# A change to a kernel

A Trainium2 kernel in Tile for eight cores. Each change is traced through the code before it is run; then its result is given, and at the end why.

## The inputs

From the reference program:

~~~python
kernel_name = 'mk_audio_tower_d1_tok_audfeat512_r4_a30714'
~~~

The reference program's inputs, by name, type and shape, before any split over the cores:

~~~text
x: bfloat16 [64, 375, 128]
L0_tok_W: bfloat16 [128, 2048]
L0_tok_b: bfloat16 [128]
L0_attn_w_qkv: bfloat16 [128, 384]
L0_attn_w_out: bfloat16 [128, 128]
L0_attn_b_out: bfloat16 [128]
L0_ffn_w1: bfloat16 [64, 128, 256]
L0_ffn_b1: bfloat16 [64, 256]
L0_ffn_w2: bfloat16 [64, 256, 128]
L0_ffn_b2: bfloat16 [64, 128]
L0_ffn_router_w: bfloat16 [128, 64]
L0_ffn_router_b: bfloat16 [64]
~~~

## The kernel

This version passes the check below.

~~~python
import numpy as np
import ml_dtypes
from concourse import mybir
BF = mybir.dt.bfloat16
F32 = mybir.dt.float32
AF = mybir.ActivationFunctionType
OP = mybir.AluOpType
AX = mybir.AxisListType
NP = 4
NT = 46
TOK = 368
E = 64
H = 256
D = 128
def input_shard_spec():
    return {"x": (("core_a", "core_b", "hbm"), None, None)}
def _consts():
    bf = ml_dtypes.bfloat16
    ident = np.eye(128, dtype=np.float32)
    kmask = np.zeros((128, 8, NT), np.float32)
    for h in range(8):
        kmask[16 * h:16 * h + 16, h, :] = 0.25
    vmask = np.zeros((128, 34), np.float32)
    vmask[0:46, 0:16] = 1.0
    vmask[46:92, 16:32] = 1.0
    vmask[0:46, 32] = 1.0
    vmask[46:92, 33] = 1.0
    allc = np.concatenate([ident, kmask.reshape(128, -1), vmask], axis=1)
    return allc.astype(bf)
def kernel(tc, ins, outs):
    nc = tc.nc
    x, out = ins["x"], outs[0]
    ctab = nc.inline_tensor(_consts(), name="ctab")
    NC_ = 128 + 8 * NT + 34
    NPB = 4
    ET = mybir.EngineType
    GT = 184
    CE = 16
    dcomb = [nc.dram_tensor(f"dcomb{g}", [E, GT], BF) for g in range(2)]
    with tc.sbuf_pool(name="big", bufs=1) as big, tc.sbuf_pool(name="wk", bufs=2) as wk, \
            tc.manual_schedule(engines={ET.PE, ET.Activation, ET.DVE, ET.Pool}):
        cst = big.tile([128, NC_], BF, name="cst")
        ident = cst[:, 0:128]
        kmask = cst[:, 128:128 + 8 * NT]
        vmask = cst[:, 128 + 8 * NT:NC_]
        X = big.tile([96, NP, 8, 128], BF, name="X")
        xT = [big.tile([128, 1032], BF, name=f"xT{j}") for j in range(NP)]
        xTv = [t[:, 0:1024].rearrange("d (r s m) -> d r s m", r=8, s=2) for t in xT]
        xf = x[:, :, :].flatten().rearrange("(r d) -> r d", d=128)
        Wsb = big.tile([128, 2048], BF, name="Wsb")
        wqkv = big.tile([128, 384], BF, name="wqkv")
        wout = big.tile([128, 128], BF, name="wout")
        brow = big.tile([1, 2, 128], BF, name="brow")
        rw = big.tile([128, E], BF, name="rw")
        rbrow = big.tile([1, E], BF, name="rbrow")
        rlast = big.tile([1, E], BF, name="rlast")
        b2sb = big.tile([E, D], BF, name="b2sb")
        w1 = big.tile([128, E, H], BF, name="w1")
        w2 = big.tile([128, E, 2, D], BF, name="w2")
        w1d, w2d, b1d = ins["L0_ffn_w1"], ins["L0_ffn_w2"], ins["L0_ffn_b1"]
        def xrows(b, n):
            return xf[375 * b:375 * b + n, :].rearrange("(m r) d -> m (r d)", r=8)
        def load_x1(s, j):
            nc.sync.dma_start(out=X[48 * s:48 * s + 48, j].rearrange("m r d -> m (r d)"), in_=xrows(2 * j + s, 384))
        wz = big.tile([128, 512], BF, name="wz")
        nc.vector.memset(wz[:], 0.0)
        nc.vector.memset(X[64:96, 3, :, :], 0.0)
        nc.scalar.dma_start(out=cst[:, 0:128], in_=ctab[:, 0:128])
        nc.scalar.dma_start(out=Wsb[:, 0:1024], in_=ins["L0_tok_W"][:, 0:1024])
        nc.scalar.dma_start(out=Wsb[:, 1024:2048], in_=ins["L0_tok_W"][:, 1024:2048])
        nc.scalar.dma_start(out=cst[:, 128:NC_], in_=ctab[:, 128:NC_])
        for j in range(3):
            load_x1(0, j)
            load_x1(1, j)
        load_x1(0, 3)
        nc.sync.dma_start(out=X[48:80, 3].rearrange("m r d -> m (r d)"), in_=xrows(7, 256))
        nc.sync.dma_start(out=X[80:94, 3].rearrange("m r d -> m (r d)"),
                          in_=xf[2625 + 256:2625 + 368, :].rearrange("(m r) d -> m (r d)", r=8))
        nc.sync.dma_start(out=X[94:95, 3, 0:7].rearrange("m r d -> m (r d)"),
                          in_=xf[2625 + 368:3000, :].rearrange("(m r) d -> m (r d)", r=7))
        nc.gpsimd.dma_start(out=brow[:, 0], in_=ins["L0_tok_b"][:].unsqueeze(0))
        nc.gpsimd.dma_start(out=brow[:, 1], in_=ins["L0_attn_b_out"][:].unsqueeze(0))
        nc.gpsimd.dma_start(out=rlast[:], in_=ins["L0_ffn_router_w"][127:128, :])
        nc.gpsimd.dma_start(out=rbrow[:], in_=ins["L0_ffn_router_b"][:].unsqueeze(0))
        nc.gpsimd.dma_start(out=wqkv[:], in_=ins["L0_attn_w_qkv"][:, :])
        nc.gpsimd.dma_start(out=rw[:], in_=ins["L0_ffn_router_w"][:, :])
        nc.gpsimd.dma_start(out=wout[:], in_=ins["L0_attn_w_out"][:, :])
        nc.gpsimd.dma_start(out=b2sb[:], in_=ins["L0_ffn_b2"][:, :])
        lrow = []
        for k in range(NPB):
            lr = wk.tile([1, 8, H], BF, name="lr", tag="cb", bufs=6)
            nc.sync.dma_start(out=lr[:], in_=ins["L0_ffn_w1"][8 * k:8 * k + 8, 127:128, :].rearrange("e d h -> d e h"))
            lrow.append(lr)
        nc.sync.dma_start(out=w1[127:128, :, :], in_=b1d[:, :].unsqueeze(0))
        lbs = {}
        NS = 4
        def load_w1r(k, eng):
            sl = slice(8 * k, 8 * k + 8)
            eng.dma_start(out=w1[0:112, sl], in_=w1d[sl, 0:112, :].rearrange("e d h -> d e h"))
            eng.dma_start(out=w1[112:127, sl], in_=w1d[sl, 112:127, :].rearrange("e d h -> d e h"))
        def load_lb(k, eng):
            lbs[k] = wk.tile([128, 8, H], BF, name="lb", bufs=4)
            eng.dma_start(out=lbs[k][:], in_=w1d[8 * k:8 * k + 8, 127:128, :].rearrange("e d h -> d e h").to_broadcast([128, 8, H]))
        def load_w1(k, eng):
            load_w1r(k, eng)
            if k >= NPB:
                load_lb(k, eng)
        def load_w2(k, eng):
            sl = slice(8 * k, 8 * k + 8)
            eng.dma_start(out=w2[:, sl], in_=w2d[sl].rearrange("e (p c) d -> p e c d", c=2))
        for k in range(NPB):
            lbs[k] = wk.tile([128, 8, H], BF, name="lb", bufs=4)
        for k in range(NS):
            load_w1(k, nc.sync)
            load_w2(k, nc.sync)
        nc.scalar.preload_act_table_set("natural_log_exp_and_others")
        ones = big.tile([1, 128], BF, name="ones")
        nc.vector.memset(ones[:], 1.0)
        x2 = [big.tile([128, 2, 128], BF, name=f"x2_{g}") for g in range(2)]
        eps = big.tile([128, 1], F32, name="eps")
        nc.vector.memset(eps[:], 1e-5)
        mhalf = big.tile([128, 2], F32, name="mhalf")
        nc.vector.memset(mhalf[:], -0.5)
        for j in range(NP):
            nc.vector.memset(xT[j][:, 0:1024].rearrange("d (a m) -> d a m", m=64)[:, :, 48:64], 0.0)
            nc.vector.memset(xT[j][:, 1024:1032], 0.0)
        for g in range(2):
            nc.vector.memset(x2[g][:, :, 127:128], 1.0)
        Vbd = [big.tile([92, 2, 2, 4, 34], BF, name=f"Vbd{g}") for g in range(2)]
        rwp = big.tile([128, E], BF, name="rwp")
        x2T = [big.tile([128, 2, 2, NT], BF, name=f"x2T{g}") for g in range(2)]
        hb = [big.tile([128, 2, 128], BF, name=f"hb{g}") for g in range(2)]
        WT = big.tile([128, 16, 128], BF, name="WT")
        combT = [big.tile([E, 2, 2 * NT], BF, name=f"combT{g}") for g in range(2)]
        ysb = [big.tile([128, GT], BF, name=f"ysb{g}") for g in range(2)]
        osb = [big.tile([92, 2 * D], BF, name=f"osb{g}") for g in range(2)]
        every = [big.tile([92, 8, 2 * D], BF, name=f"every{g}") for g in range(2)]
        nsub = [0]
        def w1_sub(n=1):
            for _ in range(n):
                i = nsub[0]
                if i >= 16:
                    return
                sl = slice(4 * i, 4 * i + 4)
                eng = nc.vector if i >= 12 else nc.gpsimd
                eng.tensor_tensor(w1[0:127, sl], w1[0:127, sl], lbs[i // 2][0:127, 4 * (i % 2):4 * (i % 2) + 4],
                                  op=OP.subtract)
                nsub[0] += 1
        with tc.psum_pool(name="ph", bufs=1) as ph:
            hpt = [ph.tile([128, 512], F32, name=f"hps{g}") for g in range(2)]
            hps = [hpt[j // 2][:, 128 * (j % 2):128 * (j % 2) + 128] for j in range(NP)]
            y = hpt[0][:].rearrange("p (g t) -> p g t", g=2)[:, :, 0:GT]
            T = [dict(), dict()]
            wt = [None]
            def warm(n, w=128):
                for _ in range(n):
                    nc.tensor.matmul(wt[0][:, 0:w], wz[:, 0:128], wz[:, 0:w], start=True, stop=True,
                                     skip_group_check=True)
            pools = [None, None]
            def ptile(g, shape, dt=F32):
                return pools[g].tile(shape, dt, name="p", tag="p")
            def stats(g, nm):
                mv = wk.tile([128, 2, 2], F32, name=nm + "v", bufs=2)
                st = wk.tile([128, 2, 6], F32, name=nm + "s", bufs=2)
                for a in range(2):
                    nc.vector.bn_stats(st[:, a], hps[2 * g + a])
                for a in range(2):
                    nc.vector.bn_aggr(mv[:, a], st[:, a])
                T[g]["mv"] = mv
            def rstd(g, nm):
                r1 = wk.tile([128, 2], F32, name=nm + "m", bufs=2)
                nc.scalar.activation(r1[:], T[g]["mv"][:, :, 1], AF.Ln, bias=eps[:])
                r2 = wk.tile([128, 2], F32, name=nm + "e", bufs=2)
                nc.scalar.activation(r2[:], r1[:], AF.Exp, scale=-0.5)
                T[g]["rs"] = r2
            def rstd_pool(g, nm):
                r1 = wk.tile([128, 2], F32, name=nm + "m", bufs=2)
                nc.gpsimd.tensor_scalar(r1[:], T[g]["mv"][:, :, 1], 1e-5, None, op0=OP.add)
                r2 = wk.tile([128, 2], F32, name=nm + "e", bufs=2)
                nc.gpsimd.tensor_tensor(r2[:], r1[:], mhalf[:], op=OP.pow)
                T[g]["rs"] = r2
            def xpose_w(i):
                pt = ptile(0, [128, 4, 128], BF)
                Wv = Wsb[:].rearrange("e (d p) -> e p d", p=16)
                for q in range(4):
                    nc.tensor.transpose(pt[:, q], Wv[:, 4 * i + q, :], ident[:, :])
                if i % 2 == 1:
                    nc.scalar.copy(WT[:, 4 * i:4 * i + 4], pt[:])
                else:
                    nc.vector.tensor_copy(WT[:, 4 * i:4 * i + 4], pt[:])
            def warm_p(n):
                t = ptile(1, [128, 512])
                for _ in range(n):
                    nc.tensor.matmul(t[:, 0:128], wz[:, 0:128], wz[:, 0:128], start=True, stop=True)
            def s_x(j):
                g = j // 2
                pt = ptile(g, [128, 8, 96], BF)
                for r in range(8):
                    nc.tensor.transpose(pt[:, r], X[:, j, r, :], ident[0:96, 0:96])
                pv = pt[:].rearrange("d r (s m) -> d r s m", s=2)
                if j == 0:
                    nc.vector.tensor_copy(xTv[j][:, :, :, 0:48], pv)
                else:
                    nc.scalar.copy(xTv[j][:, :, :, 0:48], pv)
                nc.vector.memset(xTv[j][:, 7, :, 46:47], 0.0)
            def s_patch(j):
                if True:
                    nc.tensor.matmul(hps[j], ones[:], brow[:, 0], start=(j % 2 == 0), stop=False, skip_group_check=True)
                    for p in range(16):
                        o = 128 * (p % 8) + p // 8
                        nc.tensor.matmul(hps[j], xT[j][:, o:o + 128], WT[:, p], start=False, stop=(p == 15),
                                         skip_group_check=True)
            def s_ln1(g):
                stats(g, "a")
            def s_rs1(g):
                rstd(g, "a")
            def s_nb(g):
                nb = wk.tile([128, 1], F32, name="nb", bufs=4)
                nc.vector.scalar_tensor_tensor(nb[:], T[g]["mv"][:, 1, 0:1], -1.0, T[g]["rs"][:, 1:2], op0=OP.mult, op1=OP.mult)
                T[g]["nb"] = nb
            def norm(g, out0, out1, w):
                s_nb(g)
                nc.vector.tensor_scalar(out0, hps[2 * g][:, 0:w], T[g]["mv"][:, 0, 0:1], T[g]["rs"][:, 0:1],
                                        op0=OP.subtract, op1=OP.mult)
                nc.scalar.activation(out1, hps[2 * g + 1][:, 0:w], AF.Identity, scale=T[g]["rs"][:, 1:2], bias=T[g]["nb"][:])
            def s_st(g, a):
                if a == 0:
                    T[g]["mv"] = wk.tile([128, 2, 2], F32, name="av", bufs=2)
                    T[g]["st"] = wk.tile([128, 2, 6], F32, name="as", bufs=2)
                nc.vector.bn_stats(T[g]["st"][:, a], hps[2 * g + a])
            def s_ag(g):
                for a in range(2):
                    nc.vector.bn_aggr(T[g]["mv"][:, a], T[g]["st"][:, a])
            def s_hn(g):
                hn = wk.tile([128, 2, 128], BF, name="hn", bufs=2)
                norm(g, hn[:, 0], hn[:, 1], 128)
                T[g]["hn"] = hn
            def s_hnT(g):
                pt = ptile(g, [128, 2, 128], BF)
                for a in range(2):
                    nc.tensor.transpose(pt[:, a], T[g]["hn"][:, a], ident[:, :])
                hnT = wk.tile([128, 4, 64], BF, name="hnT", bufs=2)
                nc.scalar.copy(hnT[:].rearrange("p s n -> p (s n)"), pt[:].rearrange("p a n -> p (a n)"))
                T[g]["hnT"] = hnT
            def s_qk(g):
                hf = T[g]["hnT"][:].rearrange("p s n -> p (s n)")
                pq = ptile(g, [128, 2, 256])
                nc.tensor.matmul(pq[:, 1], wqkv[:, 128:256], hf, start=True, stop=True)
                nc.tensor.matmul(pq[:, 0], wqkv[:, 0:128], hf, start=True, stop=True)
                kT = wk.tile([128, 4, 64], BF, name="kT", bufs=2)
                nc.scalar.copy(kT[:].rearrange("p s n -> p (s n)"), pq[:, 1])
                qT = wk.tile([128, 4, 64], BF, name="qT", bufs=2)
                nc.scalar.copy(qT[:].rearrange("p s n -> p (s n)"), pq[:, 0])
                T[g].update(kT=kT, qT=qT)
            def s_hnd(g):
                hnd = wk.tile([128, 4, 2, NT], BF, name="hnd", bufs=2)
                nc.vector.tensor_copy(hnd[:], T[g]["hnT"][:, :, 0:NT].unsqueeze(2).to_broadcast([128, 4, 2, NT]))
                T[g]["hnd"] = hnd
            def s_kbd(g, a):
                if a == 0:
                    T[g]["Kbd"] = [None, None]
                Kbd = wk.tile([128, 2, 8, NT], BF, name="Kbd", bufs=4)
                nc.vector.tensor_tensor(
                    Kbd[:],
                    T[g]["kT"][:, 2 * a:2 * a + 2, 0:NT].unsqueeze(2).to_broadcast([128, 2, 8, NT]),
                    kmask.rearrange("p (h k) -> p h k", h=8).unsqueeze(1).to_broadcast([128, 2, 8, NT]), op=OP.mult)
                T[g]["Kbd"][a] = Kbd
            def s_S(g, a):
                ps = ptile(g, [128, 8, NT])
                for s in range(2):
                    nc.tensor.matmul(ps[64 * s:64 * s + 64].rearrange("p h k -> p (h k)"),
                                     T[g]["qT"][:, 2 * a + s], T[g]["Kbd"][a][:, s].rearrange("p h k -> p (h k)"),
                                     start=True, stop=True)
                T[g]["ps", a] = ps
            def s_mx(g, a):
                mx = wk.tile([128, 8], F32, name="mx", bufs=4)
                nc.vector.tensor_reduce(mx[:], T[g]["ps", a][:], op=OP.max, axis=AX.X)
                T[g]["mx", a] = mx
            def s_sub(g, a):
                sx = wk.tile([128, 8, NT], F32, name="sx", bufs=4)
                nc.vector.tensor_tensor(sx[:], T[g]["ps", a][:], T[g]["mx", a][:].unsqueeze(2).to_broadcast([128, 8, NT]),
                                        op=OP.subtract)
                T[g]["sx", a] = sx
            def s_V(g):
                pv = ptile(g, [92, 4, 128])
                for s in range(4):
                    nc.tensor.matmul(pv[:, s], T[g]["hnd"][:, s].rearrange("p a n -> p (a n)"), wqkv[:, 256:384],
                                     start=True, stop=True, skip_group_check=True)
                T[g]["pv"] = pv
            def s_Vm(g):
                pv = T[g]["pv"]
                nc.vector.tensor_tensor(
                    Vbd[g][:, :, :, :, 0:32].rearrange("p a s g c -> p (a s g) c"),
                    pv[:].rearrange("p s (g c) -> p (s g) c", c=32),
                    vmask[0:92, 0:32].unsqueeze(1).to_broadcast([92, 16, 32]), op=OP.mult)
            def s_exp(g, a):
                P = wk.tile([128, 8 * NT], BF, name="P", bufs=4)
                nc.scalar.activation(P[:], T[g]["sx", a][:].rearrange("p h k -> p (h k)"), AF.Exp)
                T[g]["P", a] = P
            def s_PT(g, a, eng):
                if a == 0:
                    T[g]["PT"] = wk.tile([92, 2, 4, 128], BF, name="PT", bufs=2)
                pp = ptile(g, [92, 4, 128], BF)
                for q in range(4):
                    nc.tensor.transpose(pp[:, q], T[g]["P", a][:, 92 * q:92 * q + 92], ident[:, :])
                if eng == "a":
                    nc.scalar.copy(T[g]["PT"][:, a], pp[:])
                else:
                    nc.vector.tensor_copy(T[g]["PT"][:, a], pp[:])
            def s_PV(g):
                po = ptile(g, [128, 2, 4, 34])
                for a in range(2):
                    for s in range(2):
                        for q in range(4):
                            nc.tensor.matmul(po[64 * s:64 * s + 64, a, q], T[g]["PT"][:, a, q, 64 * s:64 * s + 64],
                                             Vbd[g][:, a, s, q], start=True, stop=True, skip_group_check=True)
                ri = wk.tile([128, 8, 2], F32, name="ri", bufs=2)
                pog = po[:].rearrange("p a q c -> p (a q) c")
                nc.vector.reciprocal(ri[:], pog[:, :, 32:34])
                on = wk.tile([128, 2, 128], BF, name="on", bufs=2)
                nc.vector.tensor_tensor(
                    on[:].rearrange("p a (q b c) -> p (a q) b c", q=4, b=2),
                    pog[:, :, 0:32].rearrange("p g (b c) -> p g b c", b=2),
                    ri[:].unsqueeze(3).to_broadcast([128, 8, 2, 16]), op=OP.mult)
                T[g]["on"] = on
            def s_oT(g):
                pt = ptile(g, [128, 2, 128], BF)
                for a in range(2):
                    nc.tensor.transpose(pt[:, a], T[g]["on"][:, a], ident[:, :])
                oT = wk.tile([128, 2, 128], BF, name="oT", bufs=2)
                nc.scalar.copy(oT[:], pt[:])
                T[g]["oT"] = oT
            def s_bo(g):
                for a in range(2):
                    nc.tensor.matmul(hps[2 * g + a], ones[:], brow[:, 1], start=False, stop=False, skip_group_check=True)
            def s_out(g):
                for a in range(2):
                    nc.tensor.matmul(hps[2 * g + a], T[g]["oT"][:, a], wout[:], start=False, stop=True,
                                     skip_group_check=True)
            def s_ln2(g):
                stats(g, "b")
            def s_rs2(g):
                rstd(g, "b")
            def s_x2(g):
                norm(g, x2[g][:, 0, 0:127], x2[g][:, 1, 0:127], 127)
            def s_x2T(g):
                pt = ptile(g, [128, 2, 2, 64], BF)
                for a in range(2):
                    nc.tensor.transpose(pt[:, a].rearrange("p s n -> p (s n)"), x2[g][:, a], ident[:, :])
                nc.vector.tensor_copy(x2T[g][:], pt[:, :, :, 0:NT])
                nc.scalar.copy(hb[g][:], hpt[g][:, 0:256].rearrange("p (a d) -> p a d", a=2))
            def s_logit(g):
                pl = ptile(g, [92, 2, E])
                for a in range(2):
                    nc.tensor.matmul(pl[:, a], x2T[g][:, a].rearrange("p s n -> p (s n)"), rwp[:], start=True, stop=True,
                                     skip_group_check=True)
                nm = wk.tile([92, 2], F32, name="nm", bufs=2)
                nc.vector.tensor_reduce(nm[:], pl[:], op=OP.max, axis=AX.X, negate=True)
                nl = wk.tile([92, 2, E], F32, name="nl", bufs=2)
                nc.vector.tensor_scalar(nl[:], pl[:], -1.0, None, op0=OP.mult)
                T[g].update(nl=nl, pl=pl, nm=nm)
            def s_e1(g):
                e1 = wk.tile([92, 2, E], F32, name="e1", bufs=2)
                sm = wk.tile([92, 2], F32, name="sm", bufs=2)
                for a in range(2):
                    nc.scalar.activation(e1[:, a], T[g]["pl"][:, a], AF.Exp, bias=T[g]["nm"][:, a:a + 1],
                                         accum_out=sm[:, a:a + 1])
                T[g].update(e1=e1, sm=sm)
            def s_th1(g):
                nh = wk.tile([92, 2], F32, name="nh", bufs=1)
                nc.vector.tensor_scalar(nh[:], T[g]["nm"][:], 0.5, None, op0=OP.mult)
                th = wk.tile([92, 2, E], F32, name="th", bufs=2)
                for a in range(2):
                    nc.scalar.activation(th[:, a], T[g]["pl"][:, a], AF.Tanh, bias=nh[:, a:a + 1], scale=0.5)
                T[g]["th"] = th
            def s_th2(g, nm):
                th = T[g]["th"]
                nc.vector.tensor_scalar(th[:], th[:], -1.0, 1.0, op0=OP.mult, op1=OP.add)
                re = wk.tile([92, 2, E], F32, name="re", bufs=2)
                nc.vector.reciprocal(re[:], th[:])
                ex = wk.tile([92, 2, E], F32, name=nm, bufs=2)
                nc.vector.tensor_scalar(ex[:], re[:], 2.0, -1.0, op0=OP.mult, op1=OP.add)
                T[g][nm] = ex
            def s_th3(g):
                sm = wk.tile([92, 2], F32, name="sm", bufs=2)
                nc.vector.tensor_reduce(sm[:], T[g]["e1"][:], op=OP.add, axis=AX.X)
                r1 = wk.tile([92, 2], F32, name="r1", bufs=2)
                nc.vector.reciprocal(r1[:], sm[:])
                nc.vector.tensor_scalar(r1[:], r1[:], 0.5, None, op0=OP.mult)
                r2 = wk.tile([92, 2], F32, name="r2", bufs=2)
                nc.vector.tensor_scalar(r2[:], r1[:], -1.0, None, op0=OP.mult)
                th = wk.tile([92, 2, E], F32, name="th", bufs=2)
                for a in range(2):
                    nc.scalar.activation(th[:, a], T[g]["e1"][:, a], AF.Tanh, scale=r1[:, a:a + 1], bias=r2[:, a:a + 1])
                T[g]["th"] = th
            def s_top(g, rnd):
                nl = T[g]["nl"]
                m8 = wk.tile([92, 2, 8], F32, name="m8", bufs=4)
                for a in range(2):
                    nc.vector.max(m8[:, a], nl[:, a])
                if rnd == 2:
                    nc.vector.memset(m8[:, :, 6:8], 3.0e38)
                for a in range(2):
                    nc.vector.match_replace(nl[:, a], m8[:, a], nl[:, a], -3.0e38)
            def s_top0(g):
                s_top(g, 0)
            def s_r(g):
                r1 = wk.tile([92, 2], F32, name="r1", bufs=2)
                nc.vector.reciprocal(r1[:], T[g]["sm"][:])
                r2 = wk.tile([92, 2], F32, name="r2", bufs=2)
                nc.vector.tensor_scalar(r2[:], r1[:], -1.0, None, op0=OP.mult)
                T[g].update(r1=r1, r2=r2)
            def s_z(g):
                r1, r2 = T[g]["r1"], T[g]["r2"]
                z = wk.tile([92, 2, E], F32, name="z", bufs=2)
                for a in range(2):
                    nc.scalar.activation(z[:, a], T[g]["e1"][:, a], AF.Exp, scale=r1[:, a:a + 1], bias=r2[:, a:a + 1])
                T[g]["z"] = z
            def s_top1(g):
                s_top(g, 1)
            def s_top2(g):
                s_top(g, 2)
            def s_comb(g):
                cw = wk.tile([92, 2, E], F32, name="cw", bufs=2)
                cs = wk.tile([92, 2], F32, name="cs", bufs=2)
                for a in range(2):
                    nc.vector.scalar_tensor_tensor(cw[:, a], T[g]["nl"][:, a], -1.0e38, T[g]["z"][:, a], op0=OP.is_gt,
                                                   op1=OP.mult, accum_out=cs[:, a:a + 1])
                rc = wk.tile([92, 2], F32, name="rc", bufs=2)
                nc.vector.reciprocal(rc[:], cs[:])
                cmb = wk.tile([92, 2, E], BF, name="cmb", bufs=2)
                nc.vector.tensor_tensor(cmb[:], cw[:], rc[:].unsqueeze(2).to_broadcast([92, 2, E]), op=OP.mult)
                T[g]["cmb"] = cmb
            def s_combT(g):
                pc = ptile(1, [E, 2, 92], BF)
                for a in range(2):
                    nc.tensor.transpose(pc[:, a], T[g]["cmb"][:, a], ident[0:92, 0:92])
                nc.vector.tensor_copy(combT[g][:], pc[:])
                nc.sync.dma_start(out=dcomb[g][:, :], in_=combT[g][:].rearrange("e a t -> e (a t)"))
            cbs = {}
            def s_cb(g, lo, hi):
                cb = wk.tile([128, CE, GT], BF, name="cb", tag="cb", bufs=6)
                nc.sync.dma_start(out=cb[:, 0:hi - lo], in_=dcomb[g][lo:hi, :].unsqueeze(0).to_broadcast([128, hi - lo, GT]))
                for e in range(lo, hi):
                    cbs[(g, e)] = (cb, e - lo)
            def s_y0(g):
                yg = y[:, g]
                nc.tensor.matmul(yg, b2sb[:], combT[g][:].rearrange("e a t -> e (a t)"), start=(g == 0), stop=False,
                                 skip_group_check=True)
                iv = ident.rearrange("p (s n) -> p s n", s=2)[:, :, 0:NT]
                for a in range(2):
                    nc.tensor.matmul(y[:, g, 92 * a:92 * a + 92], hb[g][:, a], iv, start=False, stop=False,
                                     skip_group_check=True)
            stages = [s_patch, s_ln1, s_rs1, s_hn, s_hnT, s_qk, s_kbd, s_S, s_V, s_exp, s_PT, s_PV, s_oT, s_out,
                      s_ln2, s_rs2, s_x2, s_x2T, s_logit, s_top0, s_z, s_top1, s_top2, s_comb]
            with tc.psum_pool(name="pB", bufs=2) as pB:
                pools[1] = pB
                with tc.psum_pool(name="pA", bufs=3) as pA, tc.psum_pool(name="pW", bufs=1) as pW:
                    wt[0] = pW.tile([128, 512], F32, name="wt")
                    pools[0] = pA
                    for k in range(NPB):
                        nc.gpsimd.partition_broadcast(lbs[k][:].rearrange("p e h -> p (e h)"),
                                                      lrow[k][:].rearrange("p e h -> p (e h)"))
                    warm(5, 512)
                    s_x(0)
                    warm(2, 512)
                    s_x(1)
                    warm(2, 512)
                    xpose_w(0)
                    xpose_w(1)
                    xpose_w(2)
                    xpose_w(3)
                    nc.vector.tensor_copy(
                        Vbd[0][:, :, :, :, 32:34].rearrange("p a s g c -> p (a s g) c"),
                        vmask[0:92, 32:34].unsqueeze(1).to_broadcast([92, 16, 2]))
                    nc.vector.tensor_copy(
                        Vbd[1][:, :, :, :, 32:34].rearrange("p a s g c -> p (a s g) c"),
                        vmask[0:92, 32:34].unsqueeze(1).to_broadcast([92, 16, 2]))
                    pr = ptile(0, [128, E])
                    nc.tensor.matmul(pr[:], ones[:], rlast[:], start=True, stop=True)
                    nc.vector.tensor_tensor(rwp[:], rw[:], pr[:], op=OP.subtract)
                    nc.sync.dma_start(out=rwp[127:128, :], in_=rbrow[:])
                    s_x(2)
                    s_x(3)
                    load_w1(4, nc.sync)
                    load_w2(4, nc.sync)
                    load_w1r(5, nc.sync)
                    w1_sub(10)
                    for j in range(NP):
                        s_patch(j)
                    s_ln1(0)
                    s_rs1(0)
                    s_hn(0)
                    s_st(1, 0)
                    s_hnT(0)
                    warm(6)
                    s_st(1, 1)
                    s_ag(1)
                    s_hnd(0)
                    s_qk(0)
                    warm(10)
                    s_rs1(1)
                    s_kbd(0, 0)
                    s_kbd(0, 1)
                    s_S(0, 0)
                    s_S(0, 1)
                    s_hn(1)
                    s_mx(0, 0)
                    s_V(0)
                    s_hnT(1)
                    s_sub(0, 0)
                    s_mx(0, 1)
                    s_exp(0, 0)
                    s_bo(0)
                    s_qk(1)
                    warm(6)
                    s_sub(0, 1)
                    s_Vm(0)
                    s_PT(0, 0, "v")
                    warm(6)
                    s_exp(0, 1)
                    s_PT(0, 1, "v")
                    warm(6)
                    s_hnd(1)
                    s_kbd(1, 0)
                    s_PV(0)
                    warm(4)
                    s_kbd(1, 1)
                    s_S(1, 0)
                    s_oT(0)
                    warm(5)
                    s_mx(1, 0)
                    s_out(0)
                    s_bo(1)
                    s_ln2(0)
                    s_rs2(0)
                    s_sub(1, 0)
                    s_S(1, 1)
                    warm(16)
                    s_x2(0)
                    s_mx(1, 1)
                    s_x2T(0)
                    warm(4)
                    s_exp(1, 0)
                    s_sub(1, 1)
                    s_logit(0)
                    warm(5)
                    s_e1(0)
                    s_exp(1, 1)
                    s_r(0)
                    s_top0(0)
                    s_z(0)
                    s_top1(0)
                    s_top2(0)
                    s_comb(0)
                with tc.psum_pool(name="pf", bufs=2) as pf:
                    Bst = [lambda: (s_V(1), s_Vm(1)), lambda: s_PT(1, 0, "a"), lambda: s_PT(1, 1, "v"), lambda: s_PV(1), lambda: s_oT(1),
                           lambda: s_out(1), lambda: (s_ln2(1), rstd_pool(1, "b")), lambda: s_x2(1), lambda: s_x2T(1),
                           lambda: s_logit(1), lambda: (s_th1(1), s_top0(1)), lambda: s_th2(1, "e1"), lambda: s_th3(1),
                           lambda: s_top1(1), lambda: s_th2(1, "z"), lambda: s_top2(1), lambda: s_comb(1), lambda: s_combT(1)]
                    items = [(g, i) for g in range(2) for i in range(E // 2)]
                    NI = len(items)
                    NPE = 4
                    G = {}
                    G2 = {}
                    CP = {}
                    mp = [0]
                    qp = [0]
                    def mult(n):
                        g, i = items[n]
                        if n < NPE:
                            cbe = CP.pop(n)[:]
                        else:
                            cb, o = cbs[(g, 2 * i)]
                            cbe = cb[:, o:o + 2].rearrange("p e t -> p (e t)")
                        g2 = wk.tile([128, 2, 2 * GT], BF, name="g2", bufs=4)
                        nc.vector.tensor_tensor(g2[:], G.pop(n)[:], cbe.unsqueeze(1).to_broadcast([128, 2, 2 * GT]), op=OP.mult)
                        G2[n] = g2
                    def cpm(n):
                        g, i = items[n]
                        cp = ptile(1, [128, 2 * GT])
                        for q in range(2):
                            nc.tensor.matmul(cp[:, GT * q:GT * q + GT], ident[0:E, 2 * i + q:2 * i + q + 1].to_broadcast([E, 128]),
                                             combT[g][:].rearrange("e a t -> e (a t)"), start=True, stop=True,
                                             skip_group_check=True)
                        CP[n] = cp
                    def mm1(n):
                        g, i = items[n]
                        hh = pf.tile([128, 2, 512], F32, name="hh")
                        for q in range(2):
                            for c in range(2):
                                nc.tensor.matmul(hh[:, c, GT * q:GT * q + GT],
                                                 w1[:, 2 * i + q, :].rearrange("d (p c) -> d c p", c=2)[:, c],
                                                 x2T[g][:].rearrange("p a s n -> p (a s n)"), start=True, stop=True,
                                                 skip_group_check=True)
                        gt = wk.tile([128, 2, 2 * GT], BF, name="g", bufs=6)
                        nc.scalar.activation(gt[:], hh[:, :, 0:2 * GT], AF.Gelu)
                        G[n] = gt
                    def mm2(n):
                        g, i = items[n]
                        g2 = G2.pop(n)
                        if i == 0:
                            s_y0(g)
                        for q in range(2):
                            for c in range(2):
                                nc.tensor.matmul(y[:, g], w2[:, 2 * i + q, c], g2[:, c, GT * q:GT * q + GT], start=False,
                                                 stop=(i == E // 2 - 1 and q == 1 and c == 1), skip_group_check=True)
                    def fin1(g):
                        nc.scalar.copy(ysb[g][:], y[:, g])
                    def fin2(g):
                        po = ptile(1, [92, 2, D], BF)
                        for k in range(2):
                            nc.tensor.transpose(po[:, k], ysb[g][:].rearrange("d (i k) -> d k i", k=2)[:, k], ident[:, :])
                        nc.vector.tensor_copy(osb[g][:], po[:].rearrange("p k d -> p (k d)"))
                    for n in range(NI + 8):
                        if n >= 2 and n % 4 != 3 and Bst:
                            Bst.pop(0)()
                        if n < NI:
                            mm1(n)
                        if n == 1:
                            warm_p(12)
                            s_combT(0)
                        while mp[0] <= min(n - 1, NI - 1):
                            m = mp[0]
                            if m < NPE:
                                cpm(m)
                            mult(m)
                            mp[0] += 1
                        while qp[0] <= min(n - (2 if n < 6 or n >= NI else 3), NI - 1):
                            mm2(qp[0])
                            if qp[0] == 31:
                                fin1(0)
                            if qp[0] == 33:
                                fin2(0)
                            qp[0] += 1
                        if n == 1:
                            load_lb(5, nc.sync)
                            s_cb(0, 2 * NPE, 16)
                            s_cb(0, 16, 32)
                            load_w2(5, nc.sync)
                            s_cb(0, 32, 48)
                            load_w1(6, nc.sync)
                            s_cb(0, 48, 56)
                            load_w1(7, nc.sync)
                            load_w2(6, nc.sync)
                            s_cb(0, 56, 64)
                            load_w2(7, nc.sync)
                            w1_sub(2)
                        elif n in (19, 20, 23, 25):
                            w1_sub(1)
                        if n > 1 and not Bst and (1, 0) not in cbs:
                            for k in range(4):
                                s_cb(1, CE * k, CE * k + CE)
                        if mp[0] == NI and qp[0] == NI:
                            break
                    fin1(1)
                    fin2(1)
        ov = out[:, :, :].flatten().rearrange("(r g i f) -> g i r f", r=8, g=2, f=2 * D) if len(out.shape) == 3 else \
            out[:, :].flatten().rearrange("(r g i f) -> g i r f", r=8, g=2, f=2 * D)
        with tc.collective(replica_groups=[list(range(8))], shared_outs=[every[0][:], every[1][:]], sems=2) as cc:
            for g in range(2):
                sem = cc.sems[g]
                inc = cc.remote_dma_broadcast_einops(every[g][:], osb[g][:], remote_sem=sem, repeat="R p f -> S p R f")
                cc.wait_inc(sem, inc, acquire=[every[g][:]])
        for g in range(2):
            nc.sync.dma_start(out=ov[g], in_=every[g][:])
~~~

## The check

Each version is built for the chip and then run in the instruction-level simulator with its race detector on. The run must end, and the outputs must be finite and agree with the reference within bounds. A version can fail by a data race, a semaphore race, a deadlock, NaN or inf, wrong values, a read of memory that it has not written, or a refusal by the build. The simulator fills memory that was never written with NaN and refuses most reads of bytes that still belong to an earlier tile. Tile gives a tile its slot at its first write; tiles of one tag take their slots in the order in which the code first writes them, while other ready work may be reordered; a deadlock over slots is found when the kernel is built. The race detector takes semaphore waits and drains, with what follows from them, as order. Queue order serves between TensorE's matmuls and transposes, except in the row-tile case below; on another engine it does not order a compute instruction's write after an earlier compute instruction's read, whatever the distance. It also counts as data races, when nothing orders them, two engines on one PSUM bank and 32-partition quadrant, reads included; two matmuls from different row tiles of one tiling mode into one bank and quadrant; and two Pool instructions in which different Q7 cores both read or both write the same 16 partitions, the cores being counted from each operand's start partition. A wait on an engine's compute instruction covers its earlier compute instructions. Most reads of SBUF or PSUM bytes last written under another tensor's name are refused, padding included.

## Change 1, to the kernel above

~~~diff
--- before.py
+++ after.py
@@ -65,33 +65,26 @@
         wz = big.tile([128, 512], BF, name="wz")
         nc.vector.memset(wz[:], 0.0)
         nc.vector.memset(X[64:96, 3, :, :], 0.0)
+        lrow = w2[0:1, 32:64].rearrange("p e c d -> p (e c d)")
+        nc.gpsimd.dma_start(out=lrow.rearrange("p (e h) -> p e h", h=H), in_=w1d[0:32, 127:128, :].rearrange("e d h -> d e h"))
         nc.scalar.dma_start(out=cst[:, 0:128], in_=ctab[:, 0:128])
         nc.scalar.dma_start(out=Wsb[:, 0:1024], in_=ins["L0_tok_W"][:, 0:1024])
-        nc.scalar.dma_start(out=Wsb[:, 1024:2048], in_=ins["L0_tok_W"][:, 1024:2048])
+        nc.scalar.dma_start(out=brow[:, 0], in_=ins["L0_tok_b"][:].unsqueeze(0))
         nc.scalar.dma_start(out=cst[:, 128:NC_], in_=ctab[:, 128:NC_])
-        for j in range(3):
-            load_x1(0, j)
-            load_x1(1, j)
+        nc.scalar.dma_start(out=wqkv[:], in_=ins["L0_attn_w_qkv"][:, :])
+        load_x1(0, 0)
+        nc.sync.dma_start(out=Wsb[:, 1024:2048], in_=ins["L0_tok_W"][:, 1024:2048])
+        load_x1(1, 0)
+        load_x1(0, 1)
+        load_x1(1, 1)
+        load_x1(0, 2)
+        load_x1(1, 2)
         load_x1(0, 3)
         nc.sync.dma_start(out=X[48:80, 3].rearrange("m r d -> m (r d)"), in_=xrows(7, 256))
         nc.sync.dma_start(out=X[80:94, 3].rearrange("m r d -> m (r d)"),
                           in_=xf[2625 + 256:2625 + 368, :].rearrange("(m r) d -> m (r d)", r=8))
         nc.sync.dma_start(out=X[94:95, 3, 0:7].rearrange("m r d -> m (r d)"),
                           in_=xf[2625 + 368:3000, :].rearrange("(m r) d -> m (r d)", r=7))
-        nc.gpsimd.dma_start(out=brow[:, 0], in_=ins["L0_tok_b"][:].unsqueeze(0))
-        nc.gpsimd.dma_start(out=brow[:, 1], in_=ins["L0_attn_b_out"][:].unsqueeze(0))
-        nc.gpsimd.dma_start(out=rlast[:], in_=ins["L0_ffn_router_w"][127:128, :])
-        nc.gpsimd.dma_start(out=rbrow[:], in_=ins["L0_ffn_router_b"][:].unsqueeze(0))
-        nc.gpsimd.dma_start(out=wqkv[:], in_=ins["L0_attn_w_qkv"][:, :])
-        nc.gpsimd.dma_start(out=rw[:], in_=ins["L0_ffn_router_w"][:, :])
-        nc.gpsimd.dma_start(out=wout[:], in_=ins["L0_attn_w_out"][:, :])
-        nc.gpsimd.dma_start(out=b2sb[:], in_=ins["L0_ffn_b2"][:, :])
-        lrow = []
-        for k in range(NPB):
-            lr = wk.tile([1, 8, H], BF, name="lr", tag="cb", bufs=6)
-            nc.sync.dma_start(out=lr[:], in_=ins["L0_ffn_w1"][8 * k:8 * k + 8, 127:128, :].rearrange("e d h -> d e h"))
-            lrow.append(lr)
-        nc.sync.dma_start(out=w1[127:128, :, :], in_=b1d[:, :].unsqueeze(0))
         lbs = {}
         NS = 4
         def load_w1r(k, eng):
@@ -112,7 +105,16 @@
             lbs[k] = wk.tile([128, 8, H], BF, name="lb", bufs=4)
         for k in range(NS):
             load_w1(k, nc.sync)
+            if k == 0:
+                nc.sync.dma_start(out=w1[127:128, :, :], in_=b1d[:, :].unsqueeze(0))
+                nc.sync.dma_start(out=brow[:, 1], in_=ins["L0_attn_b_out"][:].unsqueeze(0))
             load_w2(k, nc.sync)
+            if k == 0:
+                nc.sync.dma_start(out=rlast[:], in_=ins["L0_ffn_router_w"][127:128, :])
+                nc.sync.dma_start(out=rbrow[:], in_=ins["L0_ffn_router_b"][:].unsqueeze(0))
+                nc.sync.dma_start(out=rw[:], in_=ins["L0_ffn_router_w"][:, :])
+                nc.sync.dma_start(out=wout[:], in_=ins["L0_attn_w_out"][:, :])
+                nc.sync.dma_start(out=b2sb[:], in_=ins["L0_ffn_b2"][:, :])
         nc.scalar.preload_act_table_set("natural_log_exp_and_others")
         ones = big.tile([1, 128], BF, name="ones")
         nc.vector.memset(ones[:], 1.0)
@@ -142,9 +144,8 @@
                 if i >= 16:
                     return
                 sl = slice(4 * i, 4 * i + 4)
-                eng = nc.vector if i >= 12 else nc.gpsimd
-                eng.tensor_tensor(w1[0:127, sl], w1[0:127, sl], lbs[i // 2][0:127, 4 * (i % 2):4 * (i % 2) + 4],
-                                  op=OP.subtract)
+                nc.gpsimd.tensor_tensor(w1[0:127, sl], w1[0:127, sl], lbs[i // 2][0:127, 4 * (i % 2):4 * (i % 2) + 4],
+                                        op=OP.subtract)
                 nsub[0] += 1
         with tc.psum_pool(name="ph", bufs=1) as ph:
             hpt = [ph.tile([128, 512], F32, name=f"hps{g}") for g in range(2)]
@@ -192,13 +193,13 @@
                 t = ptile(1, [128, 512])
                 for _ in range(n):
                     nc.tensor.matmul(t[:, 0:128], wz[:, 0:128], wz[:, 0:128], start=True, stop=True)
-            def s_x(j):
+            def s_x(j, eng):
                 g = j // 2
                 pt = ptile(g, [128, 8, 96], BF)
                 for r in range(8):
                     nc.tensor.transpose(pt[:, r], X[:, j, r, :], ident[0:96, 0:96])
                 pv = pt[:].rearrange("d r (s m) -> d r s m", s=2)
-                if j == 0:
+                if eng == "v":
                     nc.vector.tensor_copy(xTv[j][:, :, :, 0:48], pv)
                 else:
                     nc.scalar.copy(xTv[j][:, :, :, 0:48], pv)
@@ -219,6 +220,11 @@
                 nc.vector.scalar_tensor_tensor(nb[:], T[g]["mv"][:, 1, 0:1], -1.0, T[g]["rs"][:, 1:2], op0=OP.mult, op1=OP.mult)
                 T[g]["nb"] = nb
             def norm(g, out0, out1, w):
+                if g == 0:
+                    for a, o in ((0, out0), (1, out1)):
+                        nc.vector.tensor_scalar(o, hps[2 * g + a][:, 0:w], T[g]["mv"][:, a, 0:1], T[g]["rs"][:, a:a + 1],
+                                                op0=OP.subtract, op1=OP.mult)
+                    return
                 s_nb(g)
                 nc.vector.tensor_scalar(out0, hps[2 * g][:, 0:w], T[g]["mv"][:, 0, 0:1], T[g]["rs"][:, 0:1],
                                         op0=OP.subtract, op1=OP.mult)
@@ -460,14 +466,13 @@
                     pools[0] = pA
                     for k in range(NPB):
                         nc.gpsimd.partition_broadcast(lbs[k][:].rearrange("p e h -> p (e h)"),
-                                                      lrow[k][:].rearrange("p e h -> p (e h)"))
+                                                      lrow[:, 8 * H * k:8 * H * k + 8 * H])
                     warm(5, 512)
-                    s_x(0)
-                    warm(2, 512)
-                    s_x(1)
+                    s_x(0, "v")
                     warm(2, 512)
                     xpose_w(0)
                     xpose_w(1)
+                    s_x(1, "a")
                     xpose_w(2)
                     xpose_w(3)
                     nc.vector.tensor_copy(
@@ -476,91 +481,89 @@
                     nc.vector.tensor_copy(
                         Vbd[1][:, :, :, :, 32:34].rearrange("p a s g c -> p (a s g) c"),
                         vmask[0:92, 32:34].unsqueeze(1).to_broadcast([92, 16, 2]))
+                    w1_sub(8)
+                    s_patch(0)
+                    s_x(2, "v")
+                    s_patch(1)
+                    s_ln1(0)
+                    s_x(3, "v")
+                    s_rs1(0)
+                    s_patch(2)
+                    s_hn(0)
+                    s_hnT(0)
+                    s_patch(3)
+                    s_qk(0)
+                    s_hnd(0)
+                    warm(6)
+                    s_kbd(0, 0)
+                    s_kbd(0, 1)
+                    s_S(0, 0)
+                    s_S(0, 1)
+                    s_V(0)
+                    warm(6)
+                    s_mx(0, 0)
+                    s_mx(0, 1)
+                    s_sub(0, 0)
+                    s_exp(0, 0)
+                    s_sub(0, 1)
+                    s_exp(0, 1)
+                    s_st(1, 0)
+                    s_st(1, 1)
+                    s_ag(1)
+                    s_rs1(1)
+                    s_bo(0)
+                    s_Vm(0)
+                    warm(4)
+                    s_PT(0, 0, "v")
+                    warm(5)
+                    s_PT(0, 1, "v")
+                    s_hn(1)
+                    warm(5)
+                    s_PV(0)
+                    s_hnT(1)
+                    warm(4)
+                    s_oT(0)
+                    s_qk(1)
+                    warm(4)
+                    s_out(0)
+                    s_bo(1)
+                    s_hnd(1)
+                    s_ln2(0)
+                    s_rs2(0)
                     pr = ptile(0, [128, E])
                     nc.tensor.matmul(pr[:], ones[:], rlast[:], start=True, stop=True)
                     nc.vector.tensor_tensor(rwp[:], rw[:], pr[:], op=OP.subtract)
                     nc.sync.dma_start(out=rwp[127:128, :], in_=rbrow[:])
-                    s_x(2)
-                    s_x(3)
                     load_w1(4, nc.sync)
                     load_w2(4, nc.sync)
                     load_w1r(5, nc.sync)
-                    w1_sub(10)
-                    for j in range(NP):
-                        s_patch(j)
-                    s_ln1(0)
-                    s_rs1(0)
-                    s_hn(0)
-                    s_st(1, 0)
-                    s_hnT(0)
-                    warm(6)
-                    s_st(1, 1)
-                    s_ag(1)
-                    s_hnd(0)
-                    s_qk(0)
-                    warm(10)
-                    s_rs1(1)
-                    s_kbd(0, 0)
-                    s_kbd(0, 1)
-                    s_S(0, 0)
-                    s_S(0, 1)
-                    s_hn(1)
-                    s_mx(0, 0)
-                    s_V(0)
-                    s_hnT(1)
-                    s_sub(0, 0)
-                    s_mx(0, 1)
-                    s_exp(0, 0)
-                    s_bo(0)
-                    s_qk(1)
-                    warm(6)
-                    s_sub(0, 1)
-                    s_Vm(0)
-                    s_PT(0, 0, "v")
-                    warm(6)
-                    s_exp(0, 1)
-                    s_PT(0, 1, "v")
-                    warm(6)
-                    s_hnd(1)
                     s_kbd(1, 0)
-                    s_PV(0)
-                    warm(4)
+                    warm(12)
+                    s_x2(0)
                     s_kbd(1, 1)
-                    s_S(1, 0)
-                    s_oT(0)
-                    warm(5)
-                    s_mx(1, 0)
-                    s_out(0)
-                    s_bo(1)
-                    s_ln2(0)
-                    s_rs2(0)
-                    s_sub(1, 0)
-                    s_S(1, 1)
-                    warm(16)
-                    s_x2(0)
-                    s_mx(1, 1)
                     s_x2T(0)
                     warm(4)
-                    s_exp(1, 0)
-                    s_sub(1, 1)
                     s_logit(0)
-                    warm(5)
                     s_e1(0)
-                    s_exp(1, 1)
+                    s_top0(0)
                     s_r(0)
-                    s_top0(0)
                     s_z(0)
                     s_top1(0)
                     s_top2(0)
                     s_comb(0)
                 with tc.psum_pool(name="pf", bufs=2) as pf:
-                    Bst = [lambda: (s_V(1), s_Vm(1)), lambda: s_PT(1, 0, "a"), lambda: s_PT(1, 1, "v"), lambda: s_PV(1), lambda: s_oT(1),
-                           lambda: s_out(1), lambda: (s_ln2(1), rstd_pool(1, "b")), lambda: s_x2(1), lambda: s_x2T(1),
-                           lambda: s_logit(1), lambda: (s_th1(1), s_top0(1)), lambda: s_th2(1, "e1"), lambda: s_th3(1),
-                           lambda: s_top1(1), lambda: s_th2(1, "z"), lambda: s_top2(1), lambda: s_comb(1), lambda: s_combT(1)]
+                    Bst = {
+                        6: lambda: (s_S(1, 0), s_mx(1, 0)), 7: lambda: (s_sub(1, 0), s_exp(1, 0)), 8: lambda: (s_S(1, 1), s_mx(1, 1)),
+                        9: lambda: (s_sub(1, 1), s_exp(1, 1)), 10: lambda: (s_V(1), s_Vm(1)),
+                        11: lambda: s_PT(1, 0, "v"), 12: lambda: s_PT(1, 1, "v"), 14: lambda: s_PV(1),
+                        16: lambda: s_oT(1), 17: lambda: s_out(1), 18: lambda: (s_ln2(1), rstd_pool(1, "b")),
+                        20: lambda: s_x2(1), 21: lambda: s_x2T(1), 22: lambda: s_logit(1),
+                        23: lambda: (s_th1(1), s_top0(1)), 24: lambda: s_th2(1, "e1"), 25: lambda: s_th3(1),
+                        26: lambda: s_top1(1), 27: lambda: s_th2(1, "z"), 28: lambda: (s_top2(1), s_comb(1)),
+                        29: lambda: s_combT(1)}
                     items = [(g, i) for g in range(2) for i in range(E // 2)]
                     NI = len(items)
-                    NPE = 4
+                    PEI = set(range(5)) | {32, 33, 34}
                     G = {}
                     G2 = {}
                     CP = {}
@@ -568,7 +571,7 @@
                     qp = [0]
                     def mult(n):
                         g, i = items[n]
-                        if n < NPE:
+                        if n in PEI:
                             cbe = CP.pop(n)[:]
                         else:
                             cb, o = cbs[(g, 2 * i)]
@@ -613,20 +616,21 @@
                             nc.tensor.transpose(po[:, k], ysb[g][:].rearrange("d (i k) -> d k i", k=2)[:, k], ident[:, :])
                         nc.vector.tensor_copy(osb[g][:], po[:].rearrange("p k d -> p (k d)"))
                     for n in range(NI + 8):
-                        if n >= 2 and n % 4 != 3 and Bst:
-                            Bst.pop(0)()
+                        if n in Bst:
+                            Bst[n]()
                         if n < NI:
                             mm1(n)
                         if n == 1:
-                            warm_p(12)
+                            warm_p(6)
                             s_combT(0)
+                            cpm(0)
                         while mp[0] <= min(n - 1, NI - 1):
                             m = mp[0]
-                            if m < NPE:
+                            if m in PEI and m > 0:
                                 cpm(m)
                             mult(m)
                             mp[0] += 1
-                        while qp[0] <= min(n - (2 if n < 6 or n >= NI else 3), NI - 1):
+                        while qp[0] <= min(n - (2 if n >= NI else 3), NI - 1):
                             mm2(qp[0])
                             if qp[0] == 31:
                                 fin1(0)
@@ -635,21 +639,21 @@
                             qp[0] += 1
                         if n == 1:
                             load_lb(5, nc.sync)
-                            s_cb(0, 2 * NPE, 16)
+                            s_cb(0, 10, 16)
                             s_cb(0, 16, 32)
                             load_w2(5, nc.sync)
                             s_cb(0, 32, 48)
                             load_w1(6, nc.sync)
-                            s_cb(0, 48, 56)
+                            s_cb(0, 48, 64)
+                            load_w2(6, nc.sync)
                             load_w1(7, nc.sync)
-                            load_w2(6, nc.sync)
-                            s_cb(0, 56, 64)
                             load_w2(7, nc.sync)
                             w1_sub(2)
-                        elif n in (19, 20, 23, 25):
-                            w1_sub(1)
-                        if n > 1 and not Bst and (1, 0) not in cbs:
-                            for k in range(4):
+                        elif n == 18:
+                            w1_sub(6)
+                        if n == 29:
+                            s_cb(1, 6, 16)
+                            for k in range(1, 4):
                                 s_cb(1, CE * k, CE * k + CE)
                         if mp[0] == NI and qp[0] == NI:
                             break
~~~

### Trace

1. The hunks, in the diff's order.
- Loads: `lrow` becomes a view of `w2[0:1, 32:64]`, filled by one Pool DMA. `brow[:, 0]` and `wqkv` move to the scalar queue. The second half of `Wsb` and the router, `wout` and `b2sb` loads move to sync. The four `lr` tiles of tag "cb" go.
- `w1_sub`: every subtract now runs on Pool.
- `s_x(j, eng)`: the caller names the engine of the copy. `norm`: for g=0 both halves run on VectorE.
- Prologue: reordered, with `w1_sub(8)` in place of 10; `pr`, `rwp` and `load_w1(4)` come later; group 1's S and exp move out to `Bst`.
- `Bst` is a dict keyed by n, with keys 6 to 29. `PEI` = {0..4, 32, 33, 34} replaces `NPE`. `cpm(0)` is emitted at n=1. The mm2 lag is 3 below NI.
- `s_cb` ranges: g0 has (10,16), (16,32), (32,48), (48,64). g1 at n=29 has (6,16) and three of 16. Six subtracts come at n=18.

2. Size of `lrow`: `w2[0:1, 32:64]` holds 32·2·128 = 8192 elements per partition, and 32 rows of H=256 are 8192. Slice k is `lrow[:, 8 * H * k:8 * H * k + 8 * H]`, 2048 elements, matching `lbs[k]` of 8·256. Expert 8k starts at 8k·256 in both. The destination is one partition with contiguous runs, and the dtype is unchanged from the old tiles. The operand is legal for Pool, since it lies in SBUF and starts at partition 0 as the old one did.

3. Can a `w2` load overwrite `lrow` before it is broadcast? `load_w2(k, nc.sync)` for k=0..3 writes experts 0..31, which are disjoint. Experts 32 and up are first loaded by `load_w2(4, nc.sync)`, written in the code after all four `partition_broadcast` calls. The bytes belong to the same tile `w2`, so the write after read is tracked and a semaphore is generated. The name also stays the same, so no foreign-tensor read arises. mm2 reads experts 32 and up after loads 4 to 7, which cover every partition. The suspicion closes.

4. The moved loads. `Wsb[:, 1024:2048]` is written before `xpose_w(0)`, whose view `"e (d p) -> e p d"` needs all columns. `brow[:, 1]` is written before `s_bo(0)`, `rlast` before `pr`, and `rw` before `rwp`. `wqkv` precedes `s_qk(0)`. Each DMA is waited on by its reader, so queue order is not relied on.

5. Subtract coverage. `w1_sub(8)` does i=0..7, experts 0..31, using `lbs[0..3]`. At n=1, i=8,9 do experts 32..39 with `lbs[4]`. At n=18, i=10..15 do experts 40..63 with `lbs[5..7]`. Does any mm1 come before its subtract? mm1(16) reads experts 32 and 33, after n=1. mm1(18) and mm1(19) read 36..39. mm1(20) reads 40 and 41, after n=18. No read comes early.

6. Tag "lb" has four slots. `load_lb` 4, 5, 6, 7 follow the last readers of 0, 1, 2, 3, all inside `w1_sub(8)`. No slot waits on code written later. At n=18 `rstd_pool(1, "b")` is emitted before `w1_sub(6)`, so it sits ahead of the subtracts in Pool's queue. All Pool operands start at partition 0, so the core assignment agrees between instructions.

7. Prologue banks. `hpt[0]` takes patch 0 (start) and patch 1 (no start), with only `s_x(2, "v")` between, in pool pB. `hpt[1]` takes patch 2 (start), then patch 3; between them `s_hnT(0)` writes pA. The Trainium skill's PSUM page says `first_mm` clears bits over the bank, so a stray start in `hpt[1]` would matter; none is printed there. `s_st(1, 0)`, `s_st(1, 1)` and `s_hn(1)` read `hpt[1]` before `s_bo(1)` adds to it. `s_bo(0)` follows both reads of `hpt[0]` in `s_hn(0)`.

8. `norm` for g=0 uses `T[g]["mv"][:, a, 0:1]` and `rs[:, a:a + 1]` as pointer scalars, both F32, with one PSUM tensor input. The arithmetic equals scale·x − mean·scale. The column-127 ones of `x2` stay intact, as w is 127.

9. Slots of pA, three of tag "p". The tightest span is S(0,0), S(0,1), V(0), all live together: three. `s_PT(0, 0, "v")` needs a slot; both `s_sub` calls and `s_Vm(0)` stand before it, so slots are free. `pr` is read by the `rwp` subtract at once. `pl` is read by `s_logit` and `s_e1(0)`. The bank count is 2 + 2 + 3 + 1 = 8, and later pf holds 2·2 = 4 in place of pA and pW.

10. Slots of pB, two. At n=1: warm tile, `pc`, then `cpm(0)`, which follows the warm tile's last matmul. At n=2..5: cpm(1..4), each read by its `mult` in the same trip. At n=6: S(1,0), read by mx and then by sub at n=7. At n=8 and 9: S(1,1). At n=10: V, with `s_Vm`. At n=22: `pl`, read until `s_th1` at n=23. At n=29: `pc`. At n=33, 34, 35: cpm(32..34). At n=36 `fin2(0)` takes one. Every older reader is emitted first, so no cycle forms.

11. Does `CP.pop(n)` always find its key? `cpm(0)` is issued once at n=1 and skipped by `m > 0`. Items 1..4 and 32..34 are issued right before `mult`. `combT[1]` is written at n=29, before n=33.

12. `cbs` keys. Item 5 needs (0,10), the first loaded. Item 31 needs (0,62), covered by (48,64). Item 35 has i=3 and needs (1,6), covered with offset 0. Eight "cb" tiles on six slots: the seventh and eighth reuse tiles read by items 5..7 and 8..15. By n=29 `mult` has been emitted through item 28, so those readers exist already.

13. Group 1 chain by n: S 6, sub/exp 7, S 8, sub/exp 9, V 10, PT 11 and 12, PV 14, oT 16, out 17, ln2 18, x2 20, x2T 21, logit 22, th1/top0 23, e1 24, th3 25, top1 26, z 27, top2/comb 28, combT 29. Each producer precedes its consumer. mm1(32) reads `x2T[1]` from n=21, and `s_y0(1)` at n=35 has `hb[1]` and `combT[1]`. Exp now falls between Gelu calls; the ScalarE page states that a back-end pass places a table load before each activation needing one.

14. g2 has four slots: at `mult(n-1)` items n−2 and n−3 are still live, so three are used. The tail: n=64 runs mult(63) and mm2 through 62, n=65 mm2(63), then break. y's bank: `s_y0(0)` starts it after `hb[0]` is copied; g=1 uses other columns with bits cleared then, so it overwrites first.

15. Weighing: no printed line reads early, reuses a slot early or forms a cycle. The riskiest new access is `lrow` inside `w2`. It closes on `load_w2(4, nc.sync)` standing after the broadcasts, under the same tile name. The forecast is a pass.

Verdict before the run: it passes the check (chance of passing: 86 in 100).

### Result

The version passed the check.

## Why change 1 passed

A near version deadlocked:

~~~text
concourse.bass_interp.DeadlockException: Deadlock detected!
Tile p_646 (needed by I-647, InstMatmult from kernel.py::195) is waiting for a slot of tag 'p' (without tag= or offset=, a tile's tag is its name) of pool 'pB' (bufs=2); all of that tag's slots are held by p_575, p_589.
If the tiles on a line above must be live at the same time, raise bufs= for their tag or give some of them another tag.
Core 0, ins I-648, InstMatmult from kernel.py::195 deadlocked waiting for instruction I-647, InstMatmult from kernel.py::195 to start in instruction I-648
[cut]
~~~

From that version to this one:

~~~diff
--- before.py
+++ after.py
@@ -543,8 +543,6 @@
                     s_kbd(1, 1)
                     s_x2T(0)
-                    s_S(1, 0)
                     warm(4)
                     s_logit(0)
-                    s_S(1, 1)
                     s_e1(0)
                     s_top0(0)
@@ -556,5 +554,5 @@
                 with tc.psum_pool(name="pf", bufs=2) as pf:
                     Bst = {
-                        6: lambda: s_mx(1, 0), 7: lambda: (s_sub(1, 0), s_exp(1, 0)), 8: lambda: s_mx(1, 1),
+                        6: lambda: (s_S(1, 0), s_mx(1, 0)), 7: lambda: (s_sub(1, 0), s_exp(1, 0)), 8: lambda: (s_S(1, 1), s_mx(1, 1)),
                         9: lambda: (s_sub(1, 1), s_exp(1, 1)), 10: lambda: (s_V(1), s_Vm(1)),
                         11: lambda: s_PT(1, 0, "v"), 12: lambda: s_PT(1, 1, "v"), 14: lambda: s_PV(1),
~~~

The near version broke in pool `pB` (bufs=2), which serves every `ptile(1, ...)`. `s_S(1, a)` takes a slot that is freed only after `s_sub(1, a)` has read it.

The passing `Bst` writes `6: lambda: (s_S(1, 0), s_mx(1, 0))`, then 7 `(s_sub(1, 0), s_exp(1, 0))`, 8 `(s_S(1, 1), s_mx(1, 1))` and 9 `(s_sub(1, 1), s_exp(1, 1))`. In code order `s_sub(1, 0)` stands before `s_S(1, 1)`, so neither S tile waits on a reader written after a later tile of the tag. At n=1 to 5 the slots therefore go to the `warm_p(6)` tile, the `pc` tile of `s_combT(0)` and `cpm(0)` to `cpm(4)`. The `warm_p` tile is never read, and its slot is free after its last matmul; each other tile's reader is written before the tile that reuses its slot.

The near version had `s_S(1, 0)` and `s_S(1, 1)` in the prologue, with their readers still at n=6 to 9. Both slots were then held when I-647 was to make the first write to p_646: the two S tiles are the only `pB` tiles whose readers are still to come there, so they are p_575 and p_589. By the hunk header `@@ -192,13 +193,13 @@`, line 195 is the matmul of `warm_p`, and the near version differs only further down, so p_646 is the `warm_p` tile. VectorE could not reach `s_mx(1, 0)`: `manual_schedule` covers PE and DVE, and the `combT` copy and `mult(0)` stand earlier and wait for TensorE work behind `warm_p`. The cycle was closed.

The deciding rule comes from the section The check and the message: a tile gets its slot at its first write and waits while all of its tag's slots are held.

The trace in hindsight. Step 10 decided it: it lists S(1,0) at n=6 with its sub at n=7, then S(1,1) at n=8 and 9, so older readers come first. Step 15 ranked `lrow` in `w2` as riskiest; the near run shows that `pB` was a sharper edge, though step 10 had closed it. The pass shows that the slots of steps 6, 9, 10, 12 and 14 suffice, and it bears out the read order of steps 3 to 5 in the simulator; the exact counts rest on the code. The table loads of step 13 rest on the ScalarE page and are not run on a chip.

To carry over. When a stage that takes a PSUM slot is moved away from its readers, list every tile of that tag first written in between and check that the held slots plus the most of these live at once fit `bufs`, with each freeing reader reachable on its engine before the waiting write.
